# A change to a kernel

A Trainium2 kernel in raw Bass. Each change is traced through the code before it is run; then its result is given, and at the end why.

## The inputs

From the reference program:

~~~python
kernel_name = 'mk_gnn_resnorm_d2_gnn_r8_cd8d7b'
~~~

The reference program's inputs, by name, type and shape:

~~~text
x: float32 [1250, 1024]
src: int32 [40000]
dst: int32 [40000]
edge_type_2: int32 [40000]
L0_gnn_ln_weight: float32 [1024]
L0_gnn_W_rel: float32 [2, 1024, 286]
L0_gnn_W_root: float32 [1024, 286]
L0_gnn_conv_bias: float32 [286]
L0_gnn_wo_weight: float32 [286, 1024]
L1_gnn_ln_in_g: float32 [1024]
L1_gnn_ln_in_b: float32 [1024]
L1_gnn_W1: float32 [1024, 512]
L1_gnn_b1: float32 [512]
L1_gnn_W2: float32 [512, 256]
L1_gnn_b2: float32 [256]
L1_gnn_layer_Wa: float32 [3, 256, 256]
L1_gnn_layer_ba: float32 [3, 256]
L1_gnn_layer_Wb: float32 [3, 256, 256]
L1_gnn_layer_bb: float32 [3, 256]
L1_gnn_layer_ng: float32 [3, 256]
L1_gnn_layer_nb: float32 [3, 256]
L1_gnn_Wd1: float32 [256, 512]
L1_gnn_bd1: float32 [512]
L1_gnn_Wd2: float32 [512, 1024]
L1_gnn_bd2: float32 [1024]
L1_gnn_out_g: float32 [1024]
L1_gnn_out_b: float32 [1024]
~~~

## The kernel

This version passes the check below. Parts that the changes do not touch are left out, as marked.

~~~python
from contextlib import ExitStack
import concourse.bass as bass
from concourse import mybir
ALU = mybir.AluOpType
ACT = mybir.ActivationFunctionType
AX = mybir.AxisListType
F32 = mybir.dt.float32
F32R = mybir.dt.float32r
F16 = mybir.dt.float16
BF16 = mybir.dt.bfloat16
I32 = mybir.dt.int32
N, D, E = 1250, 1024, 40000
P = 125
T = N // P
KD = D // 128
R, F = 2, 286
FW = 3 * F
FH = FW // 2
FA = F // 2
YH = 2 * F + 4
FB = [128, 128, F - 256]
J = 4
H = 2
JH = J // H
LOW = 128
G = E // (P * J)
GP = G + 4
W = 12
NW = -(-N // W)
C = T * W
ND = N + 24
H1, HB, L = 512, 256, 3
K1, K2 = H1 // 128, HB // 128
SPAN = 16
FAR = 4096
ROUND = 1.5 * 2 ** 23
UG = G // T
CH = [(0, 250), (250, 500), (750, 500)]
LAG = 3
EPS0, EPS = 1e-6, 1e-5
def graph_kernel(nc, x, src, dst, typ, ln_w, w_rel, w_root, conv_b, wo, g_in, b_in, w1, b1, w2, b2,
                 wa, ba, wb, bb, ng, nb, wd1, bd1, wd2, bd2, g_out, b_out, out):
    with ExitStack() as ctx:
        top = [16512]
        def at(off, name, shape, dt):
            return nc.alloc_sbuf_tensor_at(name, shape, dt, offset=off)
        def size(shape, dt):
            n = 2 if dt in (F16, BF16) else 4
            for k in shape[1:]:
                n *= k
            return -(-n // 32) * 32
        def stack(base, items):
            got = []
            for name, shape, dt in items:
                got.append(at(base, name, shape, dt))
                base += size(shape, dt)
            return got, base
        (adj, ident, eps0, epsc, xt, seln, bign, rs0, zero, rc), base = stack(top[0], [
            ("adj", [P, R, T, ND], F32R), ("ident", [128, 128], F32), ("eps0", [P, 1], F32),
            ("epsc", [P, 1], F32), ("xt", [P, D], F32), ("seln", [1, 2], I32), ("bign", [1, 2], I32), ("rs0", [P, 1], F32), ("zero", [P, 1], F32), ("rc", [P, 2, 2], F32)])
        y_base = base
        (y_hi, y_lo, y_root), base = stack(base, [
            ("y_hi", [P, T, YH], F32R), ("y_lo", [P, T, 2 * F], F32R), ("y_root", [P, T, F], F32)])
        rows = [(n, [G, J * P], d) for n, d in (
            ("src_i", I32), ("dst_i", I32), ("typ_i", I32), ("e_low", F32), ("e_code", F32),
            ("e_base", F32), ("e_far", F32), ("e_rel", F32))]
        (src_i, dst_i, typ_i, e_low, e_code, e_base, e_far, e_rel, e_blk, gmin, iota_r, gaps), end = stack(
            y_base, rows + [("e_blk", [G, J * P], F32), ("gmin", [G, H + 1], F32), ("iota_r", [128, 128], F32), ("gaps", [1, 2, 160], F32)])
        assert end <= base - size([P, 1], F32) - size([P, T, F], F32) and end > y_base
        p1 = base
# ... lines 71 to 88 left out
        def x1(t):
            return x1_first[:, t] if t < 6 else x1_rest[:, t - 6] if t < 9 else xt[:]
        adj1 = top[0] + size([P, T, ND], F32)
        adj1_end = top[0] + size([P, R, T, ND], F32)
# ... lines 93 to 101 left out
        adj_x = at(top[0], "adj_x", [P, R, T, ND], F32)
        (dT, h3T, x_bo, s5, ot), end5 = stack(top[0], [
            ("dT", [128, K1, 2 * P], F32), ("h3T", [128, K2, 2 * P], F32), ("x_bo", [P, 2, D], F32),
            ("s5", [P, 2, D], F32), ("ot", [P, 2, D], F32)])
        assert end5 <= adj1
        (h, wa_s, h_hi, h_lo, zt, st4, small4, mv4, mv5, sd5, rs5, st5), end4 = stack(y_base, [
# ... lines 108 to 118 left out
        pb = ctx.enter_context(nc.psum_tensor("banks", [128, 8, 512], F32))
        def sem(name):
            return ctx.enter_context(nc.semaphore(name))
        def tiled(a):
            return a.rearrange("(t p) d -> t p d", p=P)
        def column(a):
            return a.rearrange("(k p) -> p k", p=128)
        def spread(a):
            return a.rearrange("(o d) -> o d", o=1).broadcast_to([P, a.shape[0]])
        x_t, out_t = tiled(x), tiled(out)
        lnw_in, consts_in, edges_in, x_in, w_in = sem("lnw_in"), sem("consts_in"), sem("edges_in"), sem("x_in"), sem("w_in")
        wo_in, w2_in, wab_in, wd_in, rows_in, fin_in = (sem("wo_in"), sem("w2_in"), sem("wab_in"),
                                                        sem("wd_in"), sem("rows_in"), sem("fin_in"))
# ... lines 132 to 136 left out
                                                        sem("counts_free"))
        xn_sq, xn_sd, xn_rstd, xn_ready = sem("xn_sq"), sem("xn_sd"), sem("xn_rstd"), sem("xn_ready")
        xnT_ps, xnT_copied, proj_mm, y_copied = (sem("xnT_ps"), sem("xnT_copied"), sem("proj_mm"),
                                                 sem("y_copied"))
        s_codes, s_onehots, s_counts_mm, s_added = (sem("s_codes"), sem("s_onehots"),
                                                    sem("s_counts_mm"), sem("s_added"))
        adj_done = sem("adj_done")
        agg_mm, root_b, cnt_max, cnt_rcp, rel0_added, pre_elu, neg_part, elu_parts, elu_done = (
            sem(n) for n in ("agg_mm", "root_b", "cnt_max", "cnt_rcp", "rel0_added", "pre_elu",
                             "neg_part", "elu_parts", "elu_done"))
        adj_sum, adj_self, yT_ps, yT_copied, wo_mm, res_done, res_stats, res_mv = (
            sem(n) for n in ("adj_sum", "adj_self", "yT_ps", "yT_copied", "wo_mm", "res_done",
                             "res_stats", "res_mv"))
        ln1_sd, ln1_rstd, ln1_shift, x1_ready, x1_stats, x1_mv, ln2_sd, ln2_rstd, ln2_shift = (
            sem(n) for n in ("ln1_sd", "ln1_rstd", "ln1_shift", "x1_ready", "x1_stats", "x1_mv",
                             "ln2_sd", "ln2_rstd", "ln2_shift"))
        xh_ready, xhT_ps, hT_lo, hT_hi, r1_mm, r1_done, h_mm, h_done = (
            sem(n) for n in ("xh_ready", "xhT_ps", "hT_lo", "hT_hi", "r1_mm", "r1_done", "h_mm",
                             "h_done"))
        z_mm, z_lo, z_hi, wa_mm, r_lo, r_hi, wb_mm, z_b, z_stats, z_mv, z_sd, z_rstd = (
            sem(n) for n in ("z_mm", "z_lo", "z_hi", "wa_mm", "r_lo", "r_hi", "wb_mm", "z_b",
                             "z_stats", "z_mv", "z_sd", "z_rstd"))
        z_gain, z_bias = sem("z_gain"), sem("z_bias")
        hi_done, lo_done, adj_full = sem("hi_done"), sem("lo_done"), sem("adj_full")
        y_split, ones_set, crowd, big_ready, wide_set = (sem("y_split"), sem("ones_set"), sem("crowd"), sem("big_ready"),
                                                        sem("wide_set"))
        h3T_ps, h3T_done, d1_mm, d1_done, d2_mm, xb_done, bo_less, o_sum, o_stats, o_mv, o_sd, o_rstd = (
            sem(n) for n in ("h3T_ps", "h3T_done", "d1_mm", "d1_done", "d2_mm", "xb_done", "bo_less", "o_sum",
                             "o_stats", "o_mv", "o_sd", "o_rstd"))
        o_gain, o_res, f_stats, f_mv, f_sd, f_rstd, f_shift, f_done, xo_done = (
            sem(n) for n in ("o_gain", "o_res", "f_stats", "f_mv", "f_sd", "f_rstd", "f_shift", "f_done",
                             "xo_done"))
        tails_set = sem("tails_set")
        half_done, out_half = sem("half_done"), sem("out_half")
        out_done = [sem(f"out_done{u}") for u in range(2)]
        def window(b, q):
            return pb[0:P, b, q * R * C:(q + 1) * R * C].rearrange("p (r b w) -> p r b w", r=R, w=W)
        def wait_apart(eng, s, value):
            eng.wait_ge(s, 1)
            eng.wait_ge(s, value)
        block = ctx.enter_context(nc.Block())
        @block.sync
        def _(sp):
            for a, d in ((src_i, src), (dst_i, dst), (typ_i, typ)):
                sp.dma_start(a[:], d.rearrange("(g e) -> g e", g=G)).then_inc(edges_in, 16)
            sp.dma_start(xt[:], x_t[0]).then_inc(x_in, 16)
            with nc.allow_non_contiguous_dma(reason="vectors onto the partitions, 4 bytes each"):
                sp.dma_start(lnw[:], column(ln_w)).then_inc(lnw_in, 16)
            sp.dma_start(w_all[:, :, 0:F], w_root.rearrange("(k p) f -> p k f", p=128)).then_inc(w_in, 16)
            for r in range(R):
                sp.dma_start(w_all[:, :, (r + 1) * F:(r + 2) * F],
                             w_rel[r].rearrange("(k p) f -> p k f", p=128)).then_inc(w_in, 16)
            with sp.Fori(1, T) as t:
                sp.wait_ge(xn_ready, t)
                sp.dma_start(xt[:], x_t[bass.ds(t, 1)].rearrange("o p d -> (o p) d")).then_inc(x_in, 16)
            sp.wait_ge(xn_ready, T)
            sp.dma_start(xt[:], x_t[0]).then_inc(x_in, 16)
            sp.wait_ge(adj_done, 1)
            sp.wait_ge(proj_mm, 1 + 2 * T)
            sp.dma_start(wo_s[:, 0:2, :], wo[0:256].rearrange("(k p) d -> p k d", p=128)).then_inc(wo_in, 16)
            for q in range(2):
                sp.dma_start(wo_s[32 * q:32 * q + FB[2], 2, q * 512:(q + 1) * 512],
                             wo[256:F, q * 512:(q + 1) * 512]).then_inc(wo_in, 16)
            sp.dma_start(cb_b[:], spread(conv_b)).then_inc(wo_in, 16)
            vectors = ((g_c, g_in), (b_c, b_in), (b1_c, b1), (bd1_c, bd1))
            def next_x(t):
                sp.wait_ge(res_done, t)
                sp.dma_start(xt[:], x_t[t]).then_inc(x_in, 16)
            for t in range(1, T - 1):
                next_x(t)
                if t <= len(vectors):
                    a, d = vectors[t - 1]
                    with nc.allow_non_contiguous_dma(reason="vectors onto the partitions, 4 bytes each"):
                        sp.dma_start(a[:], column(d)).then_inc(consts_in, 16)
            sp.dma_start(b2_b[:], spread(b2)).then_inc(consts_in, 16)
            sp.wait_ge(agg_mm, T)
            sp.wait_ge(adj_sum, T)
            for f in range(K1):
                cols = slice(f * 128, (f + 1) * 128)
                sp.dma_start(w1_s[:, :, cols], w1[:, cols].rearrange("(k p) f -> p k f", p=128)).then_inc(w1_in[f], 16)
                if f == 1:
                    next_x(T - 1)
            sp.dma_start(w2_s[:], w2.rearrange("(k p) f -> p k f", p=128)).then_inc(w2_in, 16)
            def weights_of(i):
                sp.dma_start(wb_s[:], wb[i].rearrange("(k p) f -> p k f", p=128)).then_inc(wab_in, 16)
                with nc.allow_non_contiguous_dma(reason="a vector onto the partitions, 4 bytes each"):
                    sp.dma_start(ba_c[:], column(ba[i])).then_inc(wab_in, 16)
            def spread_rows(a, d):
                sp.dma_start(a[:], d.rearrange("l d -> (l d)").rearrange("(o d) -> o d", o=1)
                             .broadcast_to([P, L * HB]).rearrange("p (l d) -> p l d", l=L)).then_inc(rows_in, 16)
            sp.wait_ge(rel0_added, T)
            sp.dma_start(wa_s[:], wa[0].rearrange("(k p) f -> p k f", p=128)).then_inc(wab_in, 16)
            sp.wait_ge(wo_mm, 1 + 2 * T)
            for a, d in ((bd2_b, bd2), (go_b, g_out), (bo_b, b_out)):
                sp.dma_start(a[:], spread(d)).then_inc(fin_in, 16)
            spread_rows(bb_b, bb)
            spread_rows(ng_b, ng)
            sp.wait_ge(h_mm, 1 + T)
            weights_of(0)
            spread_rows(nb_b, nb)
            sp.dma_start(wd1_s[:], wd1.rearrange("(k p) f -> p k f", p=128)).then_inc(wd_in, 16)
            sp.dma_start(wd2_s[:], wd2.rearrange("(k p) f -> p k f", p=128)).then_inc(wd_in, 16)
            for i in range(1, L):
                sp.wait_ge(wb_mm, T * i)
                sp.dma_start(wa_s[:], wa[i].rearrange("(k p) f -> p k f", p=128)).then_inc(wab_in, 16)
                weights_of(i)
            for t in range(T - 1):
                sp.wait_ge(f_done, t + 1)
                sp.dma_start(out_t[t], ot[:, t % 2]).then_inc(out_done[t % 2], 16)
            sp.wait_ge(f_done, T)
            sp.dma_start(out_t[T - 1][:, 512:D], ot[:, (T - 1) % 2, 512:D]).then_inc(out_done[(T - 1) % 2], 16)
            for u in range(2):
                sp.wait_ge(out_done[u], 16 * T // 2)
            sp.wait_ge(out_half, 16)
        @block.gpsimd
        def _(pool):
            pool.iota(iota_r[:], [[1, 128]], base=0, channel_multiplier=0,
                      allow_small_or_imprecise_dtypes=True).then_inc(iotas, 1)
            pool.iota(iota_i[:], [[0, 1]], base=0, channel_multiplier=1,
                      allow_small_or_imprecise_dtypes=True).then_inc(iotas, 1)
            pool.iota(iota_l[:], [[1, LOW], [0, JH]], base=0, channel_multiplier=0,
                      allow_small_or_imprecise_dtypes=True).then_inc(iotas, 1)
            pool.iota(iota_c[:], [[1, R * C], [0, JH]], base=0, channel_multiplier=0,
                      allow_small_or_imprecise_dtypes=True).then_inc(iotas, 1)
            pool.wait_ge(small_set, 4)
            for b in range(T):
                for q in range(4):
                    cols = slice(q * (ND // 4), ND if q == 3 else (q + 1) * (ND // 4))
                    ins = pool.tensor_copy(adj[:, 0, b, cols], zero[:, 0:1].broadcast_to([P, cols.stop - cols.start]))
            ins.then_inc(adj_zero, 1)
            def second_norm(t):
                pool.wait_ge(ln2_shift, t + 1)
                if t >= 2:
                    pool.wait_ge(xhT_ps, 2 * t - 2)
                pool.tensor_scalar(xh[:, t % 2], x1(t), small2[:, 2, t:t + 1], small2[:, 3, t:t + 1],
                                   ALU.mult, ALU.add).then_inc(xh_ready, 1)
            def low_part(t, made):
                pool.wait_ge(hi_done, made)
                pool.tensor_tensor(h_lo[:, t], h[:, t], h_hi[:, t], ALU.subtract).then_inc(lo_done, 1)
            def with_bd2(t):
                pool.wait_ge(xh_ready, t + 1)
                pool.tensor_tensor(x1(t), x1(t), bd2_b[:], ALU.add).then_inc(xb_done, 1)
            pool.wait_ge(adj_sum, T)
            for t in range(4):
                second_norm(t)
            pool.wait_ge(fin_in, 48)
            pool.tensor_tensor(bo_b[:], bo_b[:], bd2_b[:], ALU.subtract).then_inc(bo_less, 1)
            for c in range(T // 2):
                for t in (2 * c + 4, 2 * c + 5):
                    if t < T:
                        second_norm(t)
                for t in (2 * c, 2 * c + 1):
                    low_part(t, t + 1)
                for t in (2 * c, 2 * c + 1):
                    with_bd2(t)
            with pool.Fori(1, L) as i:
                for t in range(T):
                    low_part(t, i * T + t + 1)
            pool.wait_ge(z_mm, L * len(CH))
            pool.wait_ge(bo_less, 1)
            pool.wait_ge(xb_done, T)
            for t in range(T):
                if t >= 2:
                    pool.wait_ge(o_res, t - 1)
                pool.tensor_tensor(x_bo[:, t % 2], x1(t), bo_b[:], ALU.add).then_inc(xo_done, 1)
        @block.scalar
        def _(act):
            for s in (xnT_copied, y_copied, hT_lo, r1_done, d1_done):
                act.sem_inc(s, 1)
            act.wait_ge(small_set, 4)
            act.activation(adj[:, 1].rearrange("p b d -> p (b d)"),
                           zero[:, 0:1].broadcast_to([P, T * ND]), ACT.Copy).then_inc(adj_zero, 1)
            def root_norm(t):
                act.wait_ge(x_in, (t + 1) * 16)
                act.activation(xn[:], xt[:], ACT.Square, accum_out=small1[:, 0:1]).then_inc(xn_sq, 1)
                act.wait_ge(xn_sq, t + 1)
                act.activation(small1[:, 1:2], small1[:, 0:1], ACT.Sqrt, bias=eps0[:, 0:1],
                               scale=1.0 / D).then_inc(xn_sd, 1)
                act.wait_ge(xn_rstd, t + 1)
                act.activation(xn[:], xt[:], ACT.Copy, scale=small1[:, 2:3]).then_inc(xn_ready, 1)
            def weigh(q):
                for i in range(4):
                    k = 4 * q + i
                    ins = act.activation(xnT[:, k], pb[:, 6 + q, i * P:(i + 1) * P], ACT.Copy,
                                         scale=lnw[:, k:k + 1])
                ins.then_inc(xnT_copied, 1)
            def tile_of_1(t, v, last):
                act.wait_ge(xnT_ps, t * 2 + 2)
                act.wait_ge(proj_mm, 1 + t * 2)
                weigh(1)
                if not last:
                    root_norm(t + 1)
                    act.wait_ge(xnT_ps, t * 2 + 3)
                    act.wait_ge(proj_mm, 1 + t * 2 + 1)
                    weigh(0)
                wait_apart(act, proj_mm, 1 + t * 2 + 2)
                root, hi = y_root[:, bass.ds(t, 1)], y_hi[:, bass.ds(t, 1)]
                root, hi = root.rearrange("p o f -> p (o f)"), hi.rearrange("p o f -> p (o f)")
                act.copy(root, pb[0:P, 2 + 2 * v, 0:F])
                act.copy(hi[:, 2:2 + FA], pb[0:P, 2 + 2 * v, F:FH])
                act.copy(hi[:, 2 + FA:2 + 2 * F], pb[0:P, 3 + 2 * v, 0:FH]).then_inc(y_copied, 1)
            root_norm(0)
            act.wait_ge(lnw_in, 16)
            act.wait_ge(xnT_ps, 1)
            weigh(0)
            act.wait_ge(codes_ready, 1)
            with act.Fori(0, T // 2 - 1) as i:
                for v in range(2):
                    tile_of_1(i * 2 + v, v, False)
            tile_of_1(T - 2, 0, False)
            tile_of_1(T - 1, 1, True)
            def elu_parts_of(t):
                act.wait_ge(neg_part, t + 1)
                act.activation(ybuf[:, 2], ybuf[:, 1], ACT.Exp)
                act.activation(ybuf[:, 3], ybuf[:, 0], ACT.Relu).then_inc(elu_parts, 1)
            def turned(t):
                act.wait_ge(yT_ps, t + 1)
                act.wait_ge(wo_mm, 1 + 2 * t)
                act.copy(yT[:, 0:2].rearrange("p k n -> p (k n)"), pb[:, 4, 0:2 * P])
                act.copy(yT[0:64, 2], pb[0:64, 4, 2 * P:3 * P]).then_inc(yT_copied, 1)
            def first_norm(t):
                act.wait_ge(res_mv, t + 1)
                act.activation(small2[:, 0, t:t + 1], mv[:, t, 1:2], ACT.Sqrt, bias=epsc[:, 0:1]).then_inc(ln1_sd, 1)
                act.wait_ge(ln1_shift, t + 1)
                act.activation(x1(t), x1(t), ACT.Identity, scale=small2[:, 0, t:t + 1],
                               bias=small2[:, 1, t:t + 1]).then_inc(x1_ready, 1)
            def second_sd(t):
                act.wait_ge(x1_mv, t + 1)
                act.activation(small2[:, 2, t:t + 1], mv[:, t, 3:4], ACT.Sqrt, bias=epsc[:, 0:1]).then_inc(ln2_sd, 1)
            def weigh_first(c):
                act.wait_ge(r1_mm, 1 + c * K1)
                act.wait_ge(xhT_ps, c * 4 + 1)
                for i in range(4):
                    ins = act.activation(hT[:, i, 0:P], pb[:, 0, i * P:(i + 1) * P], ACT.Identity,
                                         scale=g_c[:, i:i + 1], bias=b_c[:, i:i + 1])
                ins.then_inc(hT_lo, 1)
            def relus_of_3(c, blocks):
                for f in blocks:
                    if f == 0:
                        act.wait_ge(h_mm, 1 + c * 2)
                    act.wait_ge(r1_mm, 1 + c * K1 + f + 1)
                    act.activation(r1T[:, f], pb[:, 4 + f % 2, 0:2 * P],
                                   ACT.Relu, bias=b1_c[:, f:f + 1]).then_inc(r1_done, 1)
# ... lines 380 to 395 left out
            def high_part(t, made):
                act.wait_ge(h_done, 1 + made)
                act.copy(h_hi[:, t], h[:, t]).then_inc(hi_done, 1)
# ... lines 399 to 405 left out
            def z_copies(i):
                for c, (c0, n) in enumerate(CH):
                    act.wait_ge(z_mm, i * 3 + c + 1)
                    act.copy(zT[:, 0, c0:c0 + n], pb[:, c, 0:n]).then_inc(z_lo, 1)
            def relus_of_a(i, c):
                c0, n = CH[c]
                for f in range(K2 if c == 2 else 1):
                    act.wait_ge(wa_mm, i * 6 + 2 * c + f + 1)
                    act.activation(rT[:, f, c0:c0 + n], pb[:, 3 * f + c, 0:n], ACT.Relu,
                                   bias=ba_c[:, f:f + 1]).then_inc(r_lo, 1)
            def z_deviation(i, t):
                act.wait_ge(z_mv, i * T + t + 1)
                act.activation(small4[:, 2 + t % 2:3 + t % 2], mv4[:, t % 2, 1:2], ACT.Sqrt,
                               bias=epsc[:, 0:1]).then_inc(z_sd, 1)
            with act.Fori(0, L - 1) as i:
                z_copies(i)
                relus_of_a(i, 0)
                relus_of_a(i, 1)
                z_deviation(i, 0)
                z_deviation(i, 1)
                high_part(0, (i + 1) * T + 1)
                relus_of_a(i, 2)
                for t in range(2, T):
                    z_deviation(i, t)
                    high_part(t - 1, (i + 1) * T + t)
                high_part(T - 1, (i + 1) * T + T)
            def copies(c):
                act.wait_ge(h3T_ps, c + 1)
                act.wait_ge(d1_mm, 1 + c * K1)
                act.copy(h3T[:].rearrange("p k (u n) -> p u k n", u=2),
                         pb[:, 0, 0:4 * P].rearrange("p (u k n) -> p u k n", u=2, k=K2)).then_inc(h3T_done, 1)
            def relus(c, blocks):
                for f in blocks:
                    if f == 0:
                        act.wait_ge(d2_mm, 1 + c * 2)
                    act.wait_ge(d1_mm, 1 + c * K1 + f + 1)
                    act.activation(dT[:, f], pb[:, f % 2, 0:2 * P], ACT.Relu,
                                   bias=bd1_c[:, f:f + 1]).then_inc(d1_done, 1)
            def o_deviation(t):
                act.wait_ge(o_mv, t + 1)
                act.activation(sd5[:, t % 2, 0:1], mv5[:, t % 2, 1:2], ACT.Sqrt, bias=epsc[:, 0:1]).then_inc(o_sd, 1)
            def f_deviation(t):
                act.wait_ge(f_mv, t + 1)
                act.activation(sd5[:, t % 2, 1:2], mv5[:, t % 2, 3:4], ACT.Sqrt, bias=epsc[:, 0:1]).then_inc(f_sd, 1)
            def last_norm(t):
                act.wait_ge(f_shift, t + 1)
                if t >= 2:
                    act.wait_ge(out_done[t % 2], 16 * (t // 2))
                act.activation(ot[:, t % 2], s5[:, t % 2], ACT.Identity, scale=rs5[:, t % 2, 1:2],
                               bias=rs5[:, t % 2, 2:3]).then_inc(f_done, 1)
            i = L - 1
            z_copies(i)
            relus_of_a(i, 0)
            relus_of_a(i, 1)
            z_deviation(i, 0)
            z_deviation(i, 1)
            relus_of_a(i, 2)
            z_deviation(i, 2)
            copies(0)
            z_deviation(i, 3)
            relus(0, (0, 1))
            z_deviation(i, 4)
            relus(0, (2, 3))
            copies(1)
            for t in range(5, T):
                z_deviation(i, t)
            relus(1, range(K1))
            for t in range(0, T, 2):
                o_deviation(t)
                if t == 2:
                    relus(2, range(K1))
                elif 2 < t < T - 2:
                    relus(t // 2 + 1, (0, 1))
                f_deviation(t)
                if 2 < t < T - 2:
                    relus(t // 2 + 1, (2, 3))
                o_deviation(t + 1)
                last_norm(t)
                if t // 2 + 2 < T // 2:
                    copies(t // 2 + 2)
                f_deviation(t + 1)
                if t + 1 < T - 1:
                    last_norm(t + 1)
            t, u = T - 1, (T - 1) % 2
            act.wait_ge(f_shift, t + 1)
            act.wait_ge(out_done[u], 16 * (t // 2))
            act.activation(ot[:, u, 0:512], s5[:, u, 0:512], ACT.Identity, scale=rs5[:, u, 1:2],
                           bias=rs5[:, u, 2:3]).then_inc(half_done, 1)
            act.wait_ge(half_done, 1)
            act.dma_start(out_t[t][:, 0:512], ot[:, u, 0:512]).then_inc(out_half, 16)
        @block.tensor
        def _(pe):
            for s in (proj_mm, wo_mm, r1_mm, h_mm, d1_mm, d2_mm,):
                pe.sem_inc(s, 1)
            pe.wait_ge(small_set, 5)
            pe.wait_ge(edges_ready, 1)
            for f, a in enumerate((e_low, e_code, e_base, e_far)):
                for j in range(J):
                    pe.transpose(pb[0:P, f, j * G:(j + 1) * G], a[:, j * P:(j + 1) * P], ident[0:G, 0:G])
            for i in range(H + 1):
                ins = pe.transpose(pb[0:1, 4, i * 128:i * 128 + G], gmin[:, i:i + 1], ident[0:G, 0:G])
            ins.then_inc(edges_ps, 1)
            def count(b):
                for q in range(H):
                    for j in range(JH):
                        ins = pe.matmul(pb[:, b, q * R * C:(q + 1) * R * C], oh_low[:, b, q, :, j],
                                        oh_code[:, b, q, :, j], start=(j == 0), stop=(j == JH - 1))
                return ins
            def turn(q):
                for i in range(4):
                    k = 4 * q + i
                    ins = pe.transpose(pb[:, 6 + q, i * P:(i + 1) * P], xn[:, k * 128:(k + 1) * 128], ident[0:P, 0:P])
                ins.then_inc(xnT_ps, 1)
            def tile_of_1(t, v, last):
                for u in range(UG):
                    pe.wait_ge(onehots, t * UG + u + 1)
                    pe.wait_ge(counts_free, t * UG + u + 1)
                    count(u % 2).then_inc(counts_mm, 1)
                    if u == 0:
                        pe.wait_ge(xnT_copied, 1 + t * 2)
                        turn(1)
                        pe.wait_ge(xnT_copied, 1 + t * 2 + 1)
                        pe.wait_ge(y_split, t + 1)
                    if u == 4:
                        pe.wait_ge(xnT_copied, 1 + t * 2 + 2)
                        if not last:
                            pe.wait_ge(xn_ready, t + 2)
                            turn(0)
                    for n in range(2):
                        ins = pe.matmul(pb[0:P, 2 + 2 * v + n, 0:FH], xnT[:, u], w_all[:, u, n * FH:(n + 1) * FH],
                                        start=(u == 0), stop=(u == KD - 1))
# ... lines 537 to 550 left out
            def project(t):
# ... lines 552 to 562 left out
                for q in range(2):
                    rows = slice(32 * q, 32 * q + FB[2])
                    ins = pe.matmul(pb[0:P, 5 + q], yT[rows, 2], wo_s[rows, 2, q * 512:(q + 1) * 512],
                                    start=False, stop=True)
                    ins.then_inc(wo_mm, 1)
            def turn_chunk(c):
                for u in range(2):
                    pe.wait_ge(xh_ready, c * 2 + u + 1)
                    for q in range(2):
                        for i in range(4):
                            k = 4 * q + i
                            ins = pe.transpose(pb[:, 2 * u + q, i * P:(i + 1) * P],
                                               xh[:, u, k * 128:(k + 1) * 128], ident[0:P, 0:P])
                        ins.then_inc(xhT_ps, 1)
# ... lines 577 to 638 left out
            def passes(s):
                if s < T - 1:
                    return [(False, c, f, part) for f in range(K2) for part in (h_hi, h_lo)
                            for c in range(len(CH))]
                return [(True, c, f, part) for c in range(len(CH)) for f in range(K2)
                        for part in (h_hi, h_lo)]
# ... lines 645 to 660 left out
            def first(i, c):
                c0, n = CH[c]
                pe.wait_ge(z_lo, i * 3 + c + 1)
                pe.wait_ge(z_hi, i * 3 + c + 1)
                for f in range(K2):
                    for k in range(K2):
                        ins = pe.matmul(pb[:, 3 * f + c, 0:n], wa_s[:, k, f * 128:(f + 1) * 128],
                                        zT[:, k, c0:c0 + n], start=(k == 0), stop=(k == K2 - 1))
                    ins.then_inc(wa_mm, 1)
            def second(i, t):
                c = [c for c, (c0, n) in enumerate(CH) if c0 <= t * P < c0 + n][0]
                pe.wait_ge(r_lo, i * 4 + (1, 2, 4)[c])
                pe.wait_ge(r_hi, i * 2 + (1, 2, 2)[c])
                pe.wait_ge(z_b, 1 + i * T + max(t - 1, 0))
                for k in range(K2):
                    ins = pe.matmul(pb[0:P, 6 + t % 2, 0:HB], rT[:, k, t * P:(t + 1) * P], wb_s[:, k],
                                    start=(k == 0), stop=(k == K2 - 1))
                ins.then_inc(wb_mm, 1)
# ... lines 679 to 713 left out
            def decode_1(c, f):
                if f == 0:
                    pe.wait_ge(h3T_done, c + 1)
                    pe.wait_ge(d1_done, 1 + c * K1)
                if f >= 2:
                    pe.wait_ge(d1_done, 1 + c * K1 + f - 1)
                for k in range(K2):
                    ins = pe.matmul(pb[:, f % 2, 0:2 * P], wd1_s[:, k, f * 128:(f + 1) * 128], h3T[:, k],
                                    start=(k == 0), stop=(k == K2 - 1))
                ins.then_inc(d1_mm, 1)
            def decode_2(c, u, q):
                if q == 0:
                    pe.wait_ge(d1_done, 1 + c * K1 + K1)
                    if c > 0:
                        pe.wait_ge(o_sum, 2 * (c - 1) + u + 1)
                for k in range(K1):
                    ins = pe.matmul(pb[0:P, 2 + 2 * u + q], dT[:, k, u * P:(u + 1) * P],
                                    wd2_s[:, k, q * 512:(q + 1) * 512],
                                    start=(k == 0), stop=(k == K1 - 1))
                if q == 1:
                    ins.then_inc(d2_mm, 1)
# ... lines 735 to 767 left out
        def _(dve):
# ... lines 769 to 777 left out
            def step(ins):
                ins.then_inc(prep, 1)
                steps[0] += 1
                dve.wait_ge(prep, steps[0])
# ... lines 782 to 786 left out
            for q in range(H):
                part = slice(q * JH * P, (q + 1) * JH * P)
                dve.tensor_scalar(e_rel[:, part], e_far[:, part], gmin[:, q:q + 1], None, ALU.subtract)
            step(dve.tensor_scalar(e_blk[:], e_low[:], -float(P // 2), 1.0 / P, ALU.add, ALU.mult))
# ... lines 791 to 821 left out
            def spread_out(a, g, n):
                return a[:, bass.ds(g, 1)].rearrange("p o (q j) -> p (o q) j", q=H).rearrange(
                    "p q (o j) -> p q o j", o=1).broadcast_to([P, H, n, JH])
            def both(a, n):
                return a[:].rearrange("p (o n) j -> p o n j", o=1).broadcast_to([P, H, n, JH])
            def lows(g, b):
                return dve.tensor_tensor(oh_low[:, b], both(iota_l, LOW), spread_out(edge[:, 0], g, LOW), ALU.is_equal)
            def codes(g, b, code):
                return dve.tensor_tensor(oh_code[:, b], both(iota_c, R * C), spread_out(code, g, R * C), ALU.is_equal)
# ... lines 831 to 834 left out
            def sift(ins):
                ins.then_inc(crowd, 1)
                crowds[0] += 1
                dve.wait_ge(crowd, crowds[0])
            NG = G * H
# ... lines 840 to 848 left out
            def bases(g):
                return nc.values_load_multi_w_load_instructions(
                    mini[0:1, bass.ds(g * H, H)], engines=[mybir.EngineType.DVE], min_val=0, max_val=N - 1,
                    skip_runtime_bounds_check_because="the least dst of a half row, and every dst is a node")[1]
            def low_part(t, v):
                dve.wait_ge(y_copied, 1 + t + 1)
                hi, lo = y_hi[:, bass.ds(t, 1)], y_lo[:, bass.ds(t, 1)]
                hi, lo = hi.rearrange("p o f -> p (o f)"), lo.rearrange("p o f -> p (o f)")
                dve.tensor_tensor(lo[:, 0:FA], pb[0:P, 2 + 2 * v, F:FH], hi[:, 2:2 + FA], ALU.subtract)
                dve.tensor_tensor(lo[:, FA:2 * F], pb[0:P, 3 + 2 * v, 0:FH], hi[:, 2 + FA:2 + 2 * F],
                                  ALU.subtract).then_inc(y_split, 1)
            def tile_of_1(t, v, last, adj):
                base = bases(t * UG)
                for u in range(UG):
# ... lines 863 to 869 left out
                    dve.wait_ge(counts_free, g + 2)
                    place = adj[:, :, :, bass.ds(base[0], W)]
                    dve.tensor_tensor(place, place, window(u % 2, 0), ALU.add).then_inc(first_added, 1)
                    lows(g + 2, u % 2)
                    dve.wait_ge(first_added, g + 1)
                    place = adj[:, :, :, bass.ds(base[1], W)]
                    dve.tensor_tensor(place, place, window(u % 2, 1), ALU.add).then_inc(counts_free, 1)
                    codes(g + 2, u % 2, edge[:, 1]).then_inc(onehots, 1)
                    if u + 1 < UG:
                        base = bases(g + 1)
            def counted(adj):
                tile_of_1(0, -1, False, adj)
                with dve.Fori(0, T // 2 - 1) as i:
                    for v in range(2):
                        tile_of_1(i * 2 + v + 1, v, False, adj)
                tile_of_1(T - 1, 0, True, adj)
            def far_counted():
# ... lines 887 to 889 left out
                with dve.If(far > 0):
                    dist = farE[:, 1]
                    with dve.Fori(0, NW) as w:
# ... lines 893 to 900 left out
                        with dve.Fori(0, G) as g:
# ... lines 902 to 904 left out
                            dve.wait_ge(s_counts_mm, w * G + g + 1)
                            place = adj_x[:, :, :, bass.ds(w * W, W)]
                            for q in range(H):
                                dve.tensor_tensor(place, place, window(0, q), ALU.add).then_inc(s_added, 1)
                                dve.wait_ge(s_added, (w * G + g) * H + q + 1)
            def after_counts():
                dve.memset(small1[:, 7:8], 0.0).then_inc(adj_done, 1)
                low_part(T - 1, 1)
                dve.wait_ge(wo_in, 64)
                dve.wait_ge(y_copied, 1 + T)
                dve.memset(tails[:], 0.0).then_inc(tails_set, 1)
                dve.wait_ge(tails_set, 1)
            sums, below, exps, above, elu = (ybuf[:, i] for i in range(5))
            def twice(a):
                return a[:, 256:F].rearrange("p (o n) -> p o n", o=1).broadcast_to([P, 2, FB[2]])
            def relations(t, b, adj):
                dve.tensor_tensor(sums, y_root[:, t], cb_b[:], ALU.add).then_inc(root_b, 1)
                dve.wait_ge(agg_mm, t + 1)
                counts = pb[0:P, 2 * b:2 * b + 2].rearrange("p r c -> p (r c)")[:, 0:512 + F + 1:512 + F]
                dve.tensor_scalar(rc[:, 0], counts, 1.0, None, ALU.max).then_inc(cnt_max, 1)
                dve.wait_ge(cnt_max, t + 1)
                dve.reciprocal(rc[:, 1], rc[:, 0]).then_inc(cnt_rcp, 1)
                dve.wait_ge(cnt_rcp, t + 1)
                dve.wait_ge(root_b, t + 1)
                dve.scalar_tensor_tensor(sums, pb[0:P, 2 * b, 2:F + 2], rc[:, 1, 0:1], sums, ALU.mult, ALU.add).then_inc(rel0_added, 1)
                dve.wait_ge(rel0_added, t + 1)
                dve.scalar_tensor_tensor(sums, pb[0:P, 2 * b + 1, 0:F], rc[:, 1, 1:2], sums, ALU.mult, ALU.add).then_inc(pre_elu, 1)
                dve.wait_ge(pre_elu, t + 1)
                dve.tensor_scalar(below, sums, 0.0, None, ALU.min).then_inc(neg_part, 1)
                cols = slice(t * P, (t + 1) * P)
                dve.tensor_tensor(adj[:, 0, :, cols], adj[:, 0, :, cols], adj[:, 1, :, cols], ALU.add).then_inc(adj_sum, 1)
                dve.wait_ge(elu_parts, t + 1)
                if t > 0:
                    dve.wait_ge(yT_ps, t)
                dve.scalar_tensor_tensor(elu[:, 0:256], exps[:, 0:256], -1.0, above[:, 0:256], ALU.add, ALU.add)
                dve.scalar_tensor_tensor(tails[:].rearrange("p (q n) -> p q n", q=2)[:, :, 0:FB[2]], twice(exps), -1.0,
                                         twice(above), ALU.add, ALU.add).then_inc(elu_done, 1)
                dve.wait_ge(adj_sum, t + 1)
                dve.tensor_tensor(adj[:, 0, t, cols], adj[:, 0, t, cols], ident[0:P, 0:P], ALU.add).then_inc(adj_self, 1)
            def residual(t):
                dve.wait_ge(wo_mm, 1 + 2 * (t + 1))
                dve.wait_ge(x_in, 16 * (T + t + 1))
                dve.scalar_tensor_tensor(x1(t), xt[:], 2.0, pb[0:P, 5:7].rearrange("p a b -> p (a b)"),
                                         ALU.mult, ALU.add).then_inc(res_done, 1)
                dve.wait_ge(res_done, t + 1)
                dve.bn_stats(st2[:, 0], x1(t)[:, 0:512])
                dve.bn_stats(st2[:, 1], x1(t)[:, 512:D]).then_inc(res_stats, 1)
                dve.wait_ge(res_stats, t + 1)
                dve.bn_aggr(mv[:, t, 0:2], st2[:].rearrange("p a b -> p (a b)")).then_inc(res_mv, 1)
                dve.wait_ge(res_mv, t + 1)
            def shift(t, m, r, sd, rstd, done):
                dve.wait_ge(sd, t + 1)
                dve.reciprocal(small2[:, r, t:t + 1], small2[:, r, t:t + 1]).then_inc(rstd, 1)
                dve.wait_ge(rstd, t + 1)
                dve.scalar_tensor_tensor(small2[:, r + 1, t:t + 1], mv[:, t, m:m + 1], -1.0, small2[:, r, t:t + 1],
                                         ALU.mult, ALU.mult).then_inc(done, 1)
            def norms(t):
                shift(t, 0, 0, ln1_sd, ln1_rstd, ln1_shift)
                dve.wait_ge(x1_ready, t + 1)
                dve.bn_stats(st2[:, 0], x1(t)[:, 0:512])
                dve.bn_stats(st2[:, 1], x1(t)[:, 512:D]).then_inc(x1_stats, 1)
                dve.wait_ge(x1_stats, t + 1)
                dve.bn_aggr(mv[:, t, 2:4], st2[:].rearrange("p a b -> p (a b)")).then_inc(x1_mv, 1)
                dve.wait_ge(x1_mv, t + 1)
                shift(t, 2, 2, ln2_sd, ln2_rstd, ln2_shift)
            def weigh_turned(c):
                dve.wait_ge(r1_mm, 1 + c * K1)
                for u, q in ((0, 1), (1, 0), (1, 1)):
                    dve.wait_ge(xhT_ps, c * 4 + 2 * u + q + 1)
                    for i in range(4):
                        k = 4 * q + i
                        ins = dve.tensor_scalar(hT[:, k, u * P:(u + 1) * P], pb[:, 2 * u + q, i * P:(i + 1) * P],
                                                g_c[:, k:k + 1], b_c[:, k:k + 1], ALU.mult, ALU.add)
                ins.then_inc(hT_hi, 1)
            def first_h(c):
                for u in range(2):
                    dve.wait_ge(h_mm, 1 + c * 2 + u + 1)
                    dve.tensor_tensor(h[:, bass.ds(c * 2 + u, 1)].rearrange("p o d -> p (o d)"),
                                      pb[0:P, 6 + u, 0:HB], b2_b[:], ALU.add).then_inc(h_done, 1)
            def aggregated(adj):
                for t in range(T):
                    relations(t, t % 2, adj)
                    if t > 0:
                        residual(t - 1)
                        if t < T - 1:
                            norms(t - 1)
# ... lines 991 to 1016 left out
            def row(a, i):
                return a[:, bass.ds(i, 1)].rearrange("p o d -> p (o d)")
            def layer(i):
                for c, (c0, n) in enumerate(CH):
# ... lines 1021 to 1028 left out
                def stats(t):
                    v = i * T + t + 1
                    dve.wait_ge(wb_mm, v)
                    dve.tensor_tensor(zt[:, t % 2], pb[0:P, 6 + t % 2, 0:HB], row(bb_b, i), ALU.add).then_inc(z_b, 1)
                    dve.wait_ge(z_b, 1 + v)
                    dve.bn_stats(st4[:, t % 2], zt[:, t % 2]).then_inc(z_stats, 1)
                    wait_apart(dve, z_stats, v)
                    dve.bn_aggr(mv4[:, t % 2], st4[:, t % 2]).then_inc(z_mv, 1)
# ... lines 1037 to 1061 left out
                    dve.wait_ge(f_done, t - 1)
                dve.tensor_tensor(s5[:, u], pb[0:P, 2 + 2 * u:4 + 2 * u].rearrange("p a b -> p (a b)"),
                                  x1(t), ALU.add).then_inc(o_sum, 1)
                dve.wait_ge(o_sum, t + 1)
                dve.bn_stats(st5[:, u, 0], s5[:, u, 0:512])
                dve.bn_stats(st5[:, u, 1], s5[:, u, 512:D]).then_inc(o_stats, 1)
                dve.wait_ge(o_stats, t + 1)
                dve.bn_aggr(mv5[:, u, 0:2], st5[:, u].rearrange("p a b -> p (a b)")).then_inc(o_mv, 1)
            def last_shift(t):
                u = t % 2
                dve.wait_ge(f_sd, t + 1)
                dve.reciprocal(rs5[:, u, 1:2], sd5[:, u, 1:2]).then_inc(f_rstd, 1)
                dve.wait_ge(f_rstd, t + 1)
                dve.scalar_tensor_tensor(rs5[:, u, 2:3], mv5[:, u, 2:3], -1.0, rs5[:, u, 1:2],
                                         ALU.mult, ALU.mult).then_inc(f_shift, 1)
            def weighed(t):
                u = t % 2
                dve.wait_ge(o_mv, t + 1)
                dve.scalar_tensor_tensor(s5[:, u], s5[:, u], mv5[:, u, 0:1], go_b[:], ALU.subtract,
                                         ALU.mult).then_inc(o_gain, 1)
                dve.wait_ge(o_sd, t + 1)
                dve.reciprocal(rs5[:, u, 0:1], sd5[:, u, 0:1]).then_inc(o_rstd, 1)
                dve.wait_ge(o_rstd, t + 1)
                dve.wait_ge(xo_done, t + 1)
                dve.wait_ge(o_gain, t + 1)
                dve.scalar_tensor_tensor(s5[:, u], s5[:, u], rs5[:, u, 0:1], x_bo[:, u], ALU.mult,
                                         ALU.add).then_inc(o_res, 1)
                dve.wait_ge(o_res, t + 1)
                dve.bn_stats(st5[:, u, 0], s5[:, u, 0:512])
                dve.bn_stats(st5[:, u, 1], s5[:, u, 512:D]).then_inc(f_stats, 1)
                dve.wait_ge(f_stats, t + 1)
                dve.bn_aggr(mv5[:, u, 2:4], st5[:, u].rearrange("p a b -> p (a b)")).then_inc(f_mv, 1)
            dve.wait_ge(fin_in, 48)
            for t in range(T):
                decoded(t)
                if t > 0:
                    last_shift(t - 1)
                weighed(t)
            last_shift(T - 1)
            u = (T - 1) % 2
            dve.wait_ge(f_shift, T)
            dve.wait_ge(out_done[u], 16 * ((T - 1) // 2))
            dve.tensor_scalar(ot[:, u, 512:D], s5[:, u, 512:D], rs5[:, u, 1:2], rs5[:, u, 2:3], ALU.mult,
                              ALU.add).then_inc(f_done, 1)
_INS = ['x', 'src', 'dst', 'edge_type_2', 'L0_gnn_ln_weight', 'L0_gnn_W_rel', 'L0_gnn_W_root',
        'L0_gnn_conv_bias', 'L0_gnn_wo_weight', 'L1_gnn_ln_in_g', 'L1_gnn_ln_in_b', 'L1_gnn_W1',
        'L1_gnn_b1', 'L1_gnn_W2', 'L1_gnn_b2', 'L1_gnn_layer_Wa', 'L1_gnn_layer_ba',
        'L1_gnn_layer_Wb', 'L1_gnn_layer_bb', 'L1_gnn_layer_ng', 'L1_gnn_layer_nb', 'L1_gnn_Wd1',
        'L1_gnn_bd1', 'L1_gnn_Wd2', 'L1_gnn_bd2', 'L1_gnn_out_g', 'L1_gnn_out_b']
def kernel(**inputs):
    import numpy as _np
    import concourse.bacc as _bacc
    from concourse import mybir as _mybir
    from concourse.bass_utils import run_bass_kernel_spmd as _run
    nc = _bacc.Bacc("TRN2", target_bir_lowering=False, num_devices=1)
    arrays, args = {}, []
    for name in _INS:
        a = _np.ascontiguousarray(inputs[name])
        arrays[f"in_{name}"] = a
        args.append(nc.dram_tensor(f"in_{name}", a.shape, _mybir.dt.from_np(a.dtype), kind="ExternalInput").ap())
    out = nc.dram_tensor("out_x", (N, D), F32, kind="ExternalOutput").ap()
    graph_kernel(nc, *args, out)
    r = _run(nc, [arrays], core_ids=[0])
    return r.results[0]["out_x"]
~~~

## The check

Each version is built for the chip and then run in the instruction-level simulator with its race detector on. The run must end, and the outputs must be finite and agree with the reference within bounds. A version can fail by a data race, a semaphore race, a deadlock, NaN or inf, wrong values, a read of memory that it has not written, or a refusal by the build. The simulator fills memory that was never written with NaN and refuses most reads of bytes that still belong to an earlier tile.

## Change 1, to the kernel above

~~~diff
--- before.py
+++ after.py
@@ -12,6 +12,7 @@
 N, D, E = 1250, 1024, 40000
 P = 125
 T = N // P
+PM = P // 16 * 16
 KD = D // 128
 R, F = 2, 286
 FW = 3 * F
@@ -175,11 +176,13 @@
             eng.wait_ge(s, 1)
             eng.wait_ge(s, value)
         block = ctx.enter_context(nc.Block())
+        row_parts = (slice(0, PM), slice(PM, P))
         @block.sync
         def _(sp):
             for a, d in ((src_i, src), (dst_i, dst), (typ_i, typ)):
                 sp.dma_start(a[:], d.rearrange("(g e) -> g e", g=G)).then_inc(edges_in, 16)
-            sp.dma_start(xt[:], x_t[0]).then_inc(x_in, 16)
+            for rows in row_parts:
+                sp.dma_start(xt[rows], x_t[0][rows]).then_inc(x_in, 16)
             with nc.allow_non_contiguous_dma(reason="vectors onto the partitions, 4 bytes each"):
                 sp.dma_start(lnw[:], column(ln_w)).then_inc(lnw_in, 16)
             sp.dma_start(w_all[:, :, 0:F], w_root.rearrange("(k p) f -> p k f", p=128)).then_inc(w_in, 16)
@@ -188,9 +191,11 @@
                              w_rel[r].rearrange("(k p) f -> p k f", p=128)).then_inc(w_in, 16)
             with sp.Fori(1, T) as t:
                 sp.wait_ge(xn_ready, t)
-                sp.dma_start(xt[:], x_t[bass.ds(t, 1)].rearrange("o p d -> (o p) d")).then_inc(x_in, 16)
+                for rows in row_parts:
+                    sp.dma_start(xt[rows], x_t[bass.ds(t, 1), rows].rearrange("o p d -> (o p) d")).then_inc(x_in, 16)
             sp.wait_ge(xn_ready, T)
-            sp.dma_start(xt[:], x_t[0]).then_inc(x_in, 16)
+            for rows in row_parts:
+                sp.dma_start(xt[rows], x_t[0][rows]).then_inc(x_in, 16)
             sp.wait_ge(adj_done, 1)
             sp.wait_ge(proj_mm, 1 + 2 * T)
             sp.dma_start(wo_s[:, 0:2, :], wo[0:256].rearrange("(k p) d -> p k d", p=128)).then_inc(wo_in, 16)
@@ -201,7 +206,8 @@
             vectors = ((g_c, g_in), (b_c, b_in), (b1_c, b1), (bd1_c, bd1))
             def next_x(t):
                 sp.wait_ge(res_done, t)
-                sp.dma_start(xt[:], x_t[t]).then_inc(x_in, 16)
+                for rows in row_parts:
+                    sp.dma_start(xt[rows], x_t[t][rows]).then_inc(x_in, 16)
             for t in range(1, T - 1):
                 next_x(t)
                 if t <= len(vectors):
@@ -242,12 +248,14 @@
                 weights_of(i)
             for t in range(T - 1):
                 sp.wait_ge(f_done, t + 1)
-                sp.dma_start(out_t[t], ot[:, t % 2]).then_inc(out_done[t % 2], 16)
+                for rows in row_parts:
+                    sp.dma_start(out_t[t][rows], ot[rows, t % 2]).then_inc(out_done[t % 2], 16)
             sp.wait_ge(f_done, T)
-            sp.dma_start(out_t[T - 1][:, 512:D], ot[:, (T - 1) % 2, 512:D]).then_inc(out_done[(T - 1) % 2], 16)
+            for rows in row_parts:
+                sp.dma_start(out_t[T - 1][rows, 512:D], ot[rows, (T - 1) % 2, 512:D]).then_inc(out_done[(T - 1) % 2], 16)
             for u in range(2):
-                sp.wait_ge(out_done[u], 16 * T // 2)
-            sp.wait_ge(out_half, 16)
+                sp.wait_ge(out_done[u], 32 * T // 2)
+            sp.wait_ge(out_half, 32)
         @block.gpsimd
         def _(pool):
             pool.iota(iota_r[:], [[1, 128]], base=0, channel_multiplier=0,
@@ -307,7 +315,7 @@
             act.activation(adj[:, 1].rearrange("p b d -> p (b d)"),
                            zero[:, 0:1].broadcast_to([P, T * ND]), ACT.Copy).then_inc(adj_zero, 1)
             def root_norm(t):
-                act.wait_ge(x_in, (t + 1) * 16)
+                act.wait_ge(x_in, (t + 1) * 32)
                 act.activation(xn[:], xt[:], ACT.Square, accum_out=small1[:, 0:1]).then_inc(xn_sq, 1)
                 act.wait_ge(xn_sq, t + 1)
                 act.activation(small1[:, 1:2], small1[:, 0:1], ACT.Sqrt, bias=eps0[:, 0:1],
@@ -450,7 +458,7 @@
             def last_norm(t):
                 act.wait_ge(f_shift, t + 1)
                 if t >= 2:
-                    act.wait_ge(out_done[t % 2], 16 * (t // 2))
+                    act.wait_ge(out_done[t % 2], 32 * (t // 2))
                 act.activation(ot[:, t % 2], s5[:, t % 2], ACT.Identity, scale=rs5[:, t % 2, 1:2],
                                bias=rs5[:, t % 2, 2:3]).then_inc(f_done, 1)
             i = L - 1
@@ -488,11 +496,12 @@
                     last_norm(t + 1)
             t, u = T - 1, (T - 1) % 2
             act.wait_ge(f_shift, t + 1)
-            act.wait_ge(out_done[u], 16 * (t // 2))
+            act.wait_ge(out_done[u], 32 * (t // 2))
             act.activation(ot[:, u, 0:512], s5[:, u, 0:512], ACT.Identity, scale=rs5[:, u, 1:2],
                            bias=rs5[:, u, 2:3]).then_inc(half_done, 1)
             act.wait_ge(half_done, 1)
-            act.dma_start(out_t[t][:, 0:512], ot[:, u, 0:512]).then_inc(out_half, 16)
+            for rows in row_parts:
+                act.dma_start(out_t[t][rows, 0:512], ot[rows, u, 0:512]).then_inc(out_half, 16)
         @block.tensor
         def _(pe):
             for s in (proj_mm, wo_mm, r1_mm, h_mm, d1_mm, d2_mm,):
@@ -943,7 +952,7 @@
                 dve.tensor_tensor(adj[:, 0, t, cols], adj[:, 0, t, cols], ident[0:P, 0:P], ALU.add).then_inc(adj_self, 1)
             def residual(t):
                 dve.wait_ge(wo_mm, 1 + 2 * (t + 1))
-                dve.wait_ge(x_in, 16 * (T + t + 1))
+                dve.wait_ge(x_in, 32 * (T + t + 1))
                 dve.scalar_tensor_tensor(x1(t), xt[:], 2.0, pb[0:P, 5:7].rearrange("p a b -> p (a b)"),
                                          ALU.mult, ALU.add).then_inc(res_done, 1)
                 dve.wait_ge(res_done, t + 1)
~~~

### Trace

**Step 1. The diff in order.**
- Constants: `PM = P // 16 * 16`, which is 112.
- `row_parts = (slice(0, 112), slice(112, 125))`.
- `sync`, first load: `xt` from `x_t[0]` in two DMAs, each +16 on `x_in`.
- `sync`, Fori load: `x_t[bass.ds(t, 1), rows]` in two DMAs, each +16 on `x_in`.
- `sync`, reload of tile 0 and `next_x(t)`: the same split.
- `sync`, stores from `ot[rows, t % 2]`: two DMAs, each +16 on `out_done[t % 2]`. The last tile's right half is split likewise.
- `sync`, end waits: `out_done[u]` at `32 * T // 2`, `out_half` at 32.
- `scalar`: `root_norm` waits `(t + 1) * 32`. `last_norm` waits `32 * (t // 2)`. The final tile waits `32 * (t // 2)`. The left half store is split, each part +16 on `out_half`.
- `vector`: `residual` waits `x_in` at `32 * (T + t + 1)`.

**Step 2. Shapes and names.** The parts cover 112 + 13 = 125 rows, so every row of `xt` and `out` is moved once. `x_t[bass.ds(t, 1), rows]` is [1, 112 or 13, 1024] and rearranges to [rows, 1024], matching `xt[rows]`. Partitions are stepped only in dim 0. The builder-side name `rows = [(n, [G, J * P], d) ...]` is consumed before the engine blocks, and each engine function that loops over `row_parts` binds its own local `rows`. The operands are SBUF and DRAM, which a DMA may use. Nothing here obstructs the build.

**Step 3. Does `x_in` reach its waits, and only with both parts landed?**
- First trip: two DMAs give 32, and `root_norm(0)` waits 32.
- Middle: `sp.wait_ge(xn_ready, t)` with t = 5 comes after `root_norm(4)` has waited 160. The next pair raises `x_in` to 192, which is what `root_norm(5)` waits for.
- Last of the phase: 320 after T = 10 loads.
- The reload follows `xn_ready` at 10 and gives 352. `residual(0)` waits 32 * 11 = 352.
- `next_x(t)` follows `res_done` at t, and the last load, t = 9, gives 640. `residual(9)` waits 32 * 20 = 640.

No pair is issued before the preceding pair has been waited for in full. The Trainium skill's page on DMA warns that two DMAs in flight sharing one semaphore can satisfy an intermediate threshold early. Here the two parts do share one, but each threshold is the full sum of both, so it cannot pass on one part alone.

**Step 4. Is `xt` free when either part overwrites it?** The write of load t is behind `xn_ready` at t, raised by the Copy that reads `xt[:]` last in `root_norm(t - 1)`. The later loads are behind `res_done`, raised by the instruction reading `xt[:]`. Both parts stand after that wait on the same queue, so both are covered.

**Step 5. The end totals.** Slot 0 stores tiles 0, 2, 4, 6, 8: 5 * 32 = 160. Slot 1 stores tiles 1, 3, 5, 7 for 128, plus the two right-half parts of tile 9 for 32, also 160. `32 * T // 2` is 160. `out_half` gets 2 * 16 = 32. There is no hang there.

**Step 6. The waits before `ot` is rewritten on `scalar`.** `last_norm(2)` waits `out_done[0]` at 32, meaning tile 0 is stored. `last_norm(7)` waits `out_done[1]` at 96, meaning tiles 1, 3, 5. `last_norm(8)` waits `out_done[0]` at 128, meaning tiles 0, 2, 4, 6. The final left half waits `out_done[1]` at 32 * 4 = 128, meaning tiles 1, 3, 5, 7. All are full sums.

**Step 7. Does another engine rewrite `ot`?** The vector block ends with `dve.wait_ge(f_shift, T)`, then `dve.wait_ge(out_done[u], 16 * ((T - 1) // 2))`, then `dve.tensor_scalar(ot[:, u, 512:D], ...)`. The diff does not touch this wait. With u = 1 it asks for 16 * 4 = 64. Before the change 64 meant the stores of tiles 1, 3, 5 and 7. Now each tile adds 32, so 64 means only tiles 1 and 3. The store of tile 7 reads `ot[rows, 1]`, columns 512 to 1023 included, and its completion takes `out_done[1]` from 96 to 128.

**Step 8. Might some other chain order tile 7's store before that write?**
- `f_shift` at T comes from `last_shift(9)` on the vector engine, which waits `f_sd` at 10.
- `f_sd` at 10 comes from `f_deviation(9)` on `scalar`, issued after `last_norm(8)`. The waits on `out_done[1]` before it end with that of `last_norm(7)`, at 96: tiles 1, 3, 5. `last_norm(8)` waits only slot 0 at 128, which reaches tile 6.
- `scalar` waits `out_done[1]` at 128 only after its own `f_shift` wait, and its later signal `half_done` is awaited by `scalar` alone.
- `f_done`, which `decoded` waits for in part, tells that `ot` was written, not that a DMA finished reading it.
- `sync` issues tile 8's store after tile 7's on one queue, but the DMA page says completion is not FIFO per issuing engine. Tile 8's completion is awaited only at the end.
- On `gpsimd`, the last loop waits `o_res` and reads no `out_done`.

`decoded`, `layer` and a few others are partly left out. The printed lines show no wait covering tile 7's store. The write and the DMA read of `ot[:, 1, 512:D]` are therefore unordered.

**Step 9. Is the stale wait a semaphore race instead?** On slot 1 the levels rise by pairs: tile 3's pair is issued behind `f_done` at 4, after `last_norm(3)` waited 32, and tile 5's pair behind a wait for 64. The level 64 is met only by the complete pairs of tiles 1 and 3. The wait is well defined but too low, and being too low it cannot hang.

**Step 10. Weighing.** The loads, totals and scalar waits are consistently doubled. The one threshold left at 16 per tile lets the vector engine overwrite the right half of slot 1 while tile 7's two stores may still read it. Values may well come out right if the store is early enough, but no ordering exists, so the race detector should report a data race on `ot` on the final tile.

Verdict before the run: it fails with a data race (chance of passing: 4 in 100).

### Result

The version failed with a data race.

~~~text
RaceCondition: Single-core race (core 0)
WRITE(ot_123) without proper synchronization with prior op READ(ot_123) that updates out_done1 to 112, but this WRITE only waited on out_done1 >= 96. The prior op is SDMA packets on HWDGE queue of SP (qSPDynamicHW) engines 0,1,2,3,4,5,6,7,8,9,10,11,12,13,14,15 (#92 on engine 0).
Prior Instruction I-263 :  SP DMACopy wait:S[f_done]>=8 out=[dt.float32@out_x_set+896000:[[1024, 112], [1, 1024]]] in=[dt.float32@ot_123_set+1024:[[2048, 112], [1, 1024]]] queue=qSPDynamicHW mode=Copy oob_is_err=True cce_op=AluOpType.bypass single_packet=False ant_dge_precooked=True  update:S[out_done1]+=16
Current Instruction I-7382 : DVE TensorScalarPtr wait:S[out_done1]>=64 out=[dt.float32@ot_123_set+1536:[[2048, 125], [1, 512]]] in=[dt.float32@s5_122_set+1536:[[2048, 125], [1, 512]], dt.float32@rs5_134_set+5:[[8, 125], [1, 1]], dt.float32@rs5_134_set+6:[[8, 125], [1, 1]]] op0=AluOpType.mult reverse0=False op1=AluOpType.add reverse1=False apply_transpose=False is_tensor_scalar_addr=False is_scalar_tensor_tensor=False is_tensor_tensor_scan=False negate_second_output=False  update:S[f_done]++1
~~~

## Trying a fix

Steps 7 and 8 found this fault. The message's READ of `ot_123` by SP, behind `f_done` at 8, is tile 7's 112-row store, which lifts `out_done1` to 112. The DVE write asks for 64; the 96 it is credited with still covers only tiles 1, 3 and 5. The wait must be 32 per tile, 128.

~~~diff
--- before.py
+++ after.py
@@ -1110,5 +1110,5 @@
             u = (T - 1) % 2
             dve.wait_ge(f_shift, T)
-            dve.wait_ge(out_done[u], 16 * ((T - 1) // 2))
+            dve.wait_ge(out_done[u], 32 * ((T - 1) // 2))
             dve.tensor_scalar(ot[:, u, 512:D], s5[:, u, 512:D], rs5[:, u, 1:2], rs5[:, u, 2:3], ALU.mult,
                               ALU.add).then_inc(f_done, 1)
~~~

With u = 1 the wait becomes 32 * 4 = 128, the full sum of both parts of tiles 1, 3, 5 and 7. Tile 9's right half is stored only after this write raises `f_done`, so it cannot fill the count, and 128 is reached without it, so no hang follows. The other printed waits on `x_in`, `out_done` and `out_half` are already doubled. What remains is a wait on these semaphores in a left-out line, or a second fault hidden by the first. Chance of passing: 93 in 100.

The patched version passed the check.

The run confirms that waiting for 128 removes the race and that the version still ends with right values; the patched version was not run on a chip. The patch cures the fault: the write now follows both parts of tile 7's store. It keeps the whole split and gives up no overlap that the kernel had before the change, since the old 64 also meant four stored tiles. The printed code shows no other wait left at the old scale.

## Why change 1 failed

A DMA's data is safe only after its full increment, as the Trainium skill's DMA page has it, so a wait on the parts' semaphore that alone guards the buffer must count the full increments of every part. Before the change, 64 was four whole stores, tiles 1, 3, 5 and 7, and the same line protected the slot. A chip could be harmed: tile 7's rows could receive tile 9 values when the store is late (not run).

The trace in hindsight. The forecast was right. Step 7 decided it, and step 8 followed the other chains and found the strongest cover on slot 1 at 96, the very figure in the message. Step 9's reading of a wait that is well defined but too low also holds. Step 8 leaned on partly left-out `decoded` and `layer` and said so; the message settles that no hidden wait covered the store. The pass of the patched version bears out steps 2, 3 and 5 on the split shapes, `x_in` and the end totals, in the simulator.

To carry over. When a DMA is split into several that increment the same semaphore, recompute every wait on that semaphore in every engine's block, above all on the engine that writes the buffer only once at the end; a wait left at the old scale is too low, which cannot hang but can leave a race where nothing else gives the order.
